# Reassigning which engine empties the two projection PSUM banks, with the free semaphores now counted per bank, and the vector engine's start-up order

A Trainium2 kernel in raw Bass, reviewed for correctness before it was run.

## The reference

~~~python
import numpy as np
import jax
import jax.numpy as jnp
def _softmax(x, axis=-1):
    return jax.nn.softmax(x, axis=axis)
def _gelu(x):
    return jax.nn.gelu(x, approximate=True)
def _silu(x):
    return jax.nn.silu(x)
def _sigmoid(x):
    return jax.nn.sigmoid(x)
def _layernorm(x, axis=-1, eps=1e-05):
    m = jnp.mean(x, axis=axis, keepdims=True)
    v = jnp.var(x, axis=axis, keepdims=True)
    return (x - m) / jnp.sqrt(v + eps)
def _scatter_add(tgt, idx, src, axis=0):
    return tgt.at[idx].add(src)
def _segment_sum(src, seg, n):
    return jax.ops.segment_sum(src, seg, n)
kernel_name = 'mk_xattn_ffn_d1_seqx_r4_8e2e26'
def setup_inputs(seed: int=0):
    np.random.seed(seed)
    _w = jnp.asarray
    def _rec_inputs():
        import jax
        import jax.numpy as jnp
        _rk = jax.random.key(seed)
        x = -0.0003929 + 0.9999 * jax.random.normal(jax.random.fold_in(_rk, 1), (4, 512, 256), jnp.float32)
        _lenS = 512 - jax.random.randint(jax.random.fold_in(_rk, 7), (4,), 0, max(1, 512 // 4) + 1, jnp.int32)
        _lenS2 = 512 - jax.random.randint(jax.random.fold_in(_rk, 8), (4,), 0, max(1, 512 // 4) + 1, jnp.int32)
        _ctx_768P = jax.random.normal(jax.random.fold_in(_rk, 11), (4, 16, 192), jnp.float32)
        _ctx_768c = jax.random.dirichlet(jax.random.fold_in(_rk, 511), 0.3 * jnp.ones((16,), jnp.float32), (4, 512))
        _ctx_768t = jnp.einsum('bsk,bkd->bsd', _ctx_768c, _ctx_768P)
        _ctx_768t = _ctx_768t * jax.lax.rsqrt(jnp.mean(jnp.square(_ctx_768t)) + 1e-12) * 0.953939
        ctx_768 = -7.36909e-05 + 0.999899 * (_ctx_768t + 0.3 * jax.random.normal(jax.random.fold_in(_rk, 611), (4, 512, 192), jnp.float32))
        return (x, ctx_768)
    x, ctx_768 = _rec_inputs()
    def _L0_xattn_setup():
        import jax, jax.numpy as jnp
        import numpy as np
        IMG_DIM, TXT_DIM, HID = (256, 192, 256)
        B, LQ, LK = (8, 512, 512)
        key = jax.random.key(seed)
        ks = jax.random.split(key, 8)
        s_img = 1.0 / np.sqrt(IMG_DIM)
        s_txt = 1.0 / np.sqrt(TXT_DIM)
        return {'image_features': jax.random.normal(ks[0], (B, LQ, IMG_DIM), jnp.float32), 'text_features': jax.random.normal(ks[1], (B, LK, TXT_DIM), jnp.float32), 'Wq': jax.random.uniform(ks[2], (IMG_DIM, HID), jnp.float32, -s_img, s_img), 'bq': jax.random.uniform(ks[3], (HID,), jnp.float32, -s_img, s_img), 'Wk': jax.random.uniform(ks[4], (TXT_DIM, HID), jnp.float32, -s_txt, s_txt), 'bk': jax.random.uniform(ks[5], (HID,), jnp.float32, -s_txt, s_txt), 'Wv': jax.random.uniform(ks[6], (TXT_DIM, HID), jnp.float32, -s_txt, s_txt), 'bv': jax.random.uniform(ks[7], (HID,), jnp.float32, -s_txt, s_txt)}
    _L0_xattn_all = _L0_xattn_setup()
    _L0_xattn_in = {k: v for k, v in _L0_xattn_all.items() if k in ('Wq', 'bq', 'Wk', 'bk', 'Wv', 'bv')}
    del _L0_xattn_all
    def _L0_ffn_setup():
        import jax, jax.numpy as jnp
        import numpy as np
        B, S, H, M, E, K = (4, 512, 256, 1024, 8, 2)
        key = jax.random.key(seed)
        ks = jax.random.split(key, 6)
        x = jax.random.normal(ks[0], (B, S, H), dtype=jnp.float32)
        Wr = jax.random.normal(ks[1], (E, H), dtype=jnp.float32) * (1.0 / np.sqrt(H))
        W1 = jax.random.normal(ks[2], (E, M, H), dtype=jnp.float32) * np.sqrt(2.0 / (H + M))
        b1 = jax.random.normal(ks[3], (E, M), dtype=jnp.float32) * 1e-06
        W2 = jax.random.normal(ks[4], (E, H, M), dtype=jnp.float32) * np.sqrt(2.0 / (H + M))
        b2 = jax.random.normal(ks[5], (E, H), dtype=jnp.float32) * 1e-06
        return {'x': x, 'Wr': Wr, 'W1': W1, 'b1': b1, 'W2': W2, 'b2': b2}
    _L0_ffn_all = _L0_ffn_setup()
    _L0_ffn_in = {k: v for k, v in _L0_ffn_all.items() if k in ('Wr', 'W1', 'b1', 'W2', 'b2')}
    del _L0_ffn_all
    return {'x': x, 'ctx_768': ctx_768, 'L0_xattn_Wq': _L0_xattn_in['Wq'], 'L0_xattn_bq': _L0_xattn_in['bq'], 'L0_xattn_Wk': _L0_xattn_in['Wk'], 'L0_xattn_bk': _L0_xattn_in['bk'], 'L0_xattn_Wv': _L0_xattn_in['Wv'], 'L0_xattn_bv': _L0_xattn_in['bv'], 'L0_ffn_Wr': _L0_ffn_in['Wr'], 'L0_ffn_W1': _L0_ffn_in['W1'], 'L0_ffn_b1': _L0_ffn_in['b1'], 'L0_ffn_W2': _L0_ffn_in['W2'], 'L0_ffn_b2': _L0_ffn_in['b2']}
def reference(x, ctx_768, L0_xattn_Wq, L0_xattn_bq, L0_xattn_Wk, L0_xattn_bk, L0_xattn_Wv, L0_xattn_bv, L0_ffn_Wr, L0_ffn_W1, L0_ffn_b1, L0_ffn_W2, L0_ffn_b2):
    import jax
    import jax.numpy as jnp
    def _L0_xattn_ref(image_features, text_features, Wq, bq, Wk, bk, Wv, bv):
        import jax, jax.numpy as jnp
        import numpy as np
        IMG_DIM, TXT_DIM, HID = (256, 192, 256)
        B, LQ, LK = (8, 512, 512)
        query = jnp.einsum('bqi,ih->bqh', image_features, Wq) + bq
        key = jnp.einsum('bkt,th->bkh', text_features, Wk) + bk
        value = jnp.einsum('bkt,th->bkh', text_features, Wv) + bv
        scale = 1.0 / jnp.sqrt(jnp.asarray(HID, query.dtype))
        scores = jnp.einsum('bqh,bkh->bqk', query, key) * scale
        weights = jax.nn.softmax(scores, axis=-1)
        attended = jnp.einsum('bqk,bkh->bqh', weights, value)
        return attended
    def _L0_ffn_ref(x, Wr, W1, b1, W2, b2):
        import jax, jax.numpy as jnp
        import numpy as np
        B, S, H, M, E, K = (4, 512, 256, 1024, 8, 2)
        logits = jnp.einsum('bsh,eh->bse', x, Wr)
        probs = jax.nn.softmax(logits, axis=-1)
        top_v, top_i = jax.lax.top_k(probs, K)
        top_v = top_v / jnp.sum(top_v, axis=-1, keepdims=True)
        out = jnp.zeros_like(x)
        for e in range(E):
            w_e = jnp.sum(jnp.where(top_i == e, top_v, 0.0), axis=-1)
            h = jnp.einsum('bsh,mh->bsm', x, W1[e]) + b1[e]
            h = jax.nn.gelu(h, approximate=False)
            y = jnp.einsum('bsm,hm->bsh', h, W2[e]) + b2[e]
            out = out + y * w_e[..., None]
        return out
    x = x + _L0_xattn_ref(_layernorm(x, axis=-1), ctx_768, L0_xattn_Wq, L0_xattn_bq, L0_xattn_Wk, L0_xattn_bk, L0_xattn_Wv, L0_xattn_bv)
    x = x + _L0_ffn_ref(_layernorm(x, axis=-1), L0_ffn_Wr, L0_ffn_W1, L0_ffn_b1, L0_ffn_W2, L0_ffn_b2)
    return x
_drawn_inputs = setup_inputs
def setup_inputs(seed=0):
    import zlib
    import numpy as np
    out = dict(_drawn_inputs(seed))
    spreads = {}
    factors = {'L0_xattn_bq': 4.631, 'L0_xattn_bk': 8.0, 'L0_ffn_b1': 8.0, 'L0_ffn_b2': 8.0}
    for name, (base, spread) in spreads.items():
        noise = np.random.default_rng([zlib.crc32(name.encode()), seed]).standard_normal(out[name].shape)
        drawn = base * np.exp(spread * noise) if base else spread * noise
        out[name] = jnp.asarray(drawn.astype(out[name].dtype))
    for name, factor in factors.items():
        out[name] = (out[name] * factor).astype(out[name].dtype)
    return out
~~~

## The kernel before

This version passed the check below.

Parts that the change does not touch are left out, as marked.

~~~python
from contextlib import ExitStack
import concourse.bass as bass
from concourse import mybir
F32 = mybir.dt.float32
ALU = mybir.AluOpType
ACT = mybir.ActivationFunctionType
AX = mybir.AxisListType
P = 128
B, LQ, D = 4, 512, 256
LK, TXT = 512, 192
E, M = 8, 1024
EPS = 1e-5
SCALE = float(D) ** -0.5
QT = LQ // P
KT = LK // P
NT = B * QT
DC = D // P
MC = M // P
TXT2 = TXT - P
F16 = mybir.dt.float16
BF16 = mybir.dt.bfloat16
I32 = mybir.dt.int32
N = NT * P
ROW = D + 4
TR = 2 * P
REGION = TR + N
TILES = (2 * N + E * (TR - 1)) // TR
UNITS = 2 * E
RING = 3
XR = 2
QUARTERS = 4
MQ = MC // QUARTERS
def projection_order():
    order = [("k", 0, 0), ("k", 0, 1)] + [("v", 0, t) for t in range(KT)] + [("xt", 0, 0), ("xt", 0, 1), ("q", 0, 0), ("q", 0, 1)]
    for b in range(B):
        if b:
            order += [("x2t", b - 1, 0), ("x2t", b - 1, 1), ("logits", b - 1, 0)]
        if b + 1 < B:
            order += [("k", b + 1, 0), ("k", b + 1, 1)]
        if b + 1 < B:
            order += [("xt", b + 1, 0), ("xt", b + 1, 1)]
        if b + 1 < B:
            order += [("v", b + 1, t) for t in range(KT)]
        if b + 1 < B:
            order += [("q", b + 1, 0), ("q", b + 1, 1)]
        if b:
            order += [("rank", b - 1, 0)]
    order += [("x2t", B - 1, 0), ("x2t", B - 1, 1), ("logits", B - 1, 0), ("rank", B - 1, 0)]
    return {use: n for n, use in enumerate(order)}
def build(nc, x, ctxT, Wq, bq, Wk, bk, Wv, bv, WrT, W1T, b1, W2T, b2, rows, out):
    uses = projection_order()
    with ExitStack() as ctx:
        def psum(name, shape, dt=F32):
            return ctx.enter_context(nc.psum_tensor(name, shape, dt))
        def sem(name):
            return ctx.enter_context(nc.semaphore(name))
        def sb(name, shape, dt=F32, scope=ctx):
            return scope.enter_context(nc.sbuf_tensor(name, shape, dt))
        w1h = sb("w1h", [P, E, DC * M], F16)
        w1l = sb("w1l", [P, E, DC * M], F16)
        w2h = sb("w2h", [P, E, MC * D], F16)
        w2l = sb("w2l", [P, E, MC * D], F16)
# ... lines 63 to 136 left out
        b2_sb = sm("b2_sb", [P, E, D])
        xt = sm("xt", [P, XR, 2, ROW])
        xh = sm("xh", [P, DC, TR], F16)
        xl = sm("xl", [P, DC, TR], F16)
# ... lines 141 to 147 left out
        moe.close()
        proj = [psum(f"proj{i}", [P, 512]) for i in range(2)]
        s_ps = [psum(f"s_ps{i}", [P, 512]) for i in range(2)]
        t_ps = [psum(f"t_ps{i}", [P, 512]) for i in range(2)]
        o_ps = [psum(f"o_ps{i}", [P, 512]) for i in range(2)]
        h_ps = [s_ps[0], s_ps[1], t_ps[0], t_ps[1]]
        y_ps = o_ps
        xT_ps = proj[0]
        wk_in = sem("wk_in")
        w_in = sem("w_in")
        wr_in = sem("wr_in")
        bk_in = sem("bk_in")
        b_in = sem("b_in")
        x_in = [sem(f"x_in{i}") for i in range(2)]
        ctx_in = sem("ctx_in")
        b2_in = sem("b2_in")
        zeros_set = sem("zeros_set")
        prep = sem("prep")
        consts = sem("consts")
        bqs_ready = sem("bqs_ready")
        b1q_ready = sem("b1q_ready")
        proj_full = sem("proj_full")
        proj_free = [sem("proj_free_act"), sem("proj_free_dve")]
        stats1_ready = sem("stats1_ready")
        stats2_ready = sem("stats2_ready")
        ln_var = sem("ln_var")
        ln_rstd = sem("ln_rstd")
        xn_ready = sem("xn_ready")
        ln2_var = sem("ln2_var")
        ln2_rstd = sem("ln2_rstd")
        xn2_ready = sem("xn2_ready")
        bv_added = sem("bv_added")
        s_full = sem("s_full")
        max_ready = sem("max_ready")
        p_ready = sem("p_ready")
# ... lines 183 to 205 left out
        turned = sem("turned")
        xs_ready = sem("xs_ready")
        h_full = sem("h_full")
        g_ready = sem("g_ready")
        gs_ready = sem("gs_ready")
        y_full = sem("y_full")
        y_ready = sem("y_ready")
        xs_high = sem("xs_high")
        g_high = sem("g_high")
        y_biased = sem("y_biased")
        marked = sem("marked")
        warmed = sem("warmed")
        def unit_tiles(u):
            e = u // 2
            return (w1h[:, e, :], w1l[:, e, :]) if u % 2 == 0 else (w2h[:, e, :], w2l[:, e, :])
        def wait_rows(eng, t, slot):
            eng.wait_ge(xt_in[slot], t * (16 // XR) + (16 - slot * (16 // XR)))
        block = ctx.enter_context(nc.Block())
        @block.sync
        def _(sp):
            def load_unit(u):
                if u >= RING:
                    sp.wait_ge(low_ready, u - RING + 1)
                src = W1T[u // 2] if u % 2 == 0 else W2T[u // 2]
                c = DC if u % 2 == 0 else MC
                sp.dma_start(staged[:, u % RING, :].rearrange("p (c n) -> p c n", c=c),
                             src.rearrange("(c p) n -> p c n", p=P)).then_inc(staged_in[u % RING], 16)
            def load_ctx(b):
                if b:
                    sp.wait_ge(proj_full, uses["v", b - 1, KT - 1] + 1)
                sp.dma_start(ctx_sb[:, 0, :], ctxT[b, 0:P, :]).then_inc(ctx_in, 16)
                sp.dma_start(ctx_sb[0:TXT2, 1, :], ctxT[b, P:TXT, :]).then_inc(ctx_in, 16)
# ... lines 238 to 275 left out
        def _(pool):
# ... lines 277 to 307 left out
            def add_all(u):
                pool.wait_ge(squared, u + 1)
                nc.gpsimd.partition_all_reduce(total[:, u, :], sq[:, u, :], P, bass.bass_isa.ReduceOp.add).then_inc(summed, 1)
            def add_bv(b):
                pool.wait_ge(xn_ready, b + 1)
                for q in range(QT):
                    nc.gpsimd.tensor_tensor(x_sb[:, b % 2, q, :], x_sb[:, b % 2, q, :], bv_sb[:], ALU.add).then_inc(bv_added, 1)
            def send_rows(b, k):
                pool.wait_ge(gate_ready, b + 1)
                for q in range(QT):
                    pool.indirect_dma_start(out=rows, out_offset=bass.IndirectOffsetOnAxis(ap=place[:, b, k, q:q + 1], axis=0),
                                            in_=send[b % 2][:, q, :], in_offset=None).then_inc(sent[b % 2], 16)
            pool.wait_ge(b1q_ready, 1)
            rsqrt(0, 0, ln_var, ln_rstd)
# ... lines 322 to 347 left out
            def scatter(t, u):
                if not isinstance(t, int) or t:
                    pool.wait_ge(added, t * 32)
                for r in range(2):
                    pool.wait_ge(y_ready, t * 2 + (r + 1))
                    pool.sem_inc(half_done, 1)
                    pool.indirect_dma_start(out=out, out_offset=bass.IndirectOffsetOnAxis(ap=idx[:, u, r:r + 1], axis=0),
                                            in_=y2[:, u, r, :], in_offset=None, compute_op=ALU.add).then_inc(added, 16)
            scatter(0, 0)
            with pool.Fori(1, TILES - 1, 2) as t:
# ... lines 358 to 360 left out
        def _(pe):
            pe.wait_ge(wk_in, 32)
            def begin(use):
                n = uses[use]
                if n >= 2:
                    pe.wait_ge(proj_free[n % 2], n // 2)
                return proj[n % 2]
            def taken(use):
                pe.wait_ge(proj_free[uses[use] % 2], uses[use] // 2 + 1)
            part = [P, TXT2]
            def keys(b):
                pe.wait_ge(ctx_in, 32 * (b + 1))
                for c in range(DC):
                    bank = begin(("k", b, c))
                    for t in range(2):
                        i = nc.tensor.matmul(bank[:, 0:LK], wk_sb[0:part[t], t, c * P:(c + 1) * P],
                                             ctx_sb[0:part[t], t, :], start=(t == 0), stop=(t == 1))
                    i.then_inc(proj_full, 1)
            def values(b):
                for k in range(KT):
                    bank = begin(("v", b, k))
                    for t in range(2):
                        i = nc.tensor.matmul(bank[:, 0:D], ctx_sb[0:part[t], t, k * P:(k + 1) * P],
                                             wv_sb[0:part[t], t, :], start=(t == 0), stop=(t == 1))
                    i.then_inc(proj_full, 1)
            def turn_rows(name, b, src):
                for c in range(DC):
                    bank = begin((name, b, c))
                    for q in range(QT):
                        i = nc.tensor.transpose(bank[:, q * P:(q + 1) * P], src[:, q, c * P:(c + 1) * P], ident[:])
                    i.then_inc(proj_full, 1)
            def turn_x(b):
                pe.wait_ge(xn_ready, b + 1)
                turn_rows("xt", b, xn)
            def queries(b):
                taken(("xt", b, 0))
                taken(("xt", b, 1))
                for c in range(DC):
                    bank = begin(("q", b, c))
                    for t in range(DC):
                        i = nc.tensor.matmul(bank[:, 0:LQ], wq_sb[:, t, c * P:(c + 1) * P], normT[:, t, :],
                                             start=(t == 0), stop=(t == DC - 1))
                    i.then_inc(proj_full, 1)
            def scores(b, q):
                n = QT * b + q
# ... lines 406 to 431 left out
            def turn_normal(b):
                pe.wait_ge(xn2_ready, b + 1)
                turn_rows("x2t", b, send[b % 2])
            def logits(b):
                bank = begin(("logits", b, 0))
                taken(("x2t", b, 0))
                taken(("x2t", b, 1))
                for q in range(QT):
                    for c in range(DC):
                        i = nc.tensor.matmul(bank[:, q * E:(q + 1) * E], normT[:, c, q * P:(q + 1) * P],
                                             wr_sb[:, c, :], start=(c == 0), stop=(c == DC - 1))
                i.then_inc(proj_full, 1)
            def ranks(b):
                bank = begin(("rank", b, 0))
# ... lines 446 to 452 left out
                for k in range(QT):
                    i = nc.tensor.matmul(bank[:, n:n + E], ones[:], m[:, k * E:(k + 1) * E], start=False,
                                         stop=(k == QT - 1), skip_group_check=True)
                i.then_inc(proj_full, 1)
            keys(0)
            pe.wait_ge(w_in, 48)
# ... lines 459 to 516 left out
            def second(t, e):
                for chunks in (range(0, MC - MQ), range(MC - MQ, MC)):
                    for r in range(2):
                        if chunks[0] == 0 and (not isinstance(t, int) or t):
                            pe.wait_ge(y_ready, t * 2 + (r - 1))
                        for m in chunks:
# ... lines 523 to 525 left out
                            for k, (l, w) in enumerate(parts):
                                i = nc.tensor.matmul(y_ps[r][:, 0:D], l[:, m, r * P:(r + 1) * P],
                                                     w[:, bass.ds(e, 1), m * D:(m + 1) * D].rearrange("p a n -> p (a n)"),
                                                     start=(m == 0 and k == 0), stop=(m == MC - 1 and k == 2))
                        if chunks[-1] == MC - 1:
                            i.then_inc(y_full, 1)
            def tile(t, nxt):
                e = pe.value_load(expert_of[0:1, bass.ds(t, 1)], min_val=0, max_val=E - 1)
                hidden(t, e)
                if nxt is not None:
                    turn_tile(t + 1, nxt)
                second(t, e)
# ... lines 538 to 541 left out
            with pe.Fori(2, TILES - 2, 2) as t:
                for k in range(2):
                    tile(t + k, (k + 1) % 2)
            tile(TILES - 1, None)
        @block.scalar
        def _(act):
            act.dma_start(bk_sb[:], bk).then_inc(bk_in, 16)
            act.dma_start(bq_sb[:], bq).then_inc(b_in, 16)
            act.dma_start(b1_sb[:], b1).then_inc(b_in, 16)
            act.dma_start(bv_sb[:], bv.partition_broadcast(P)).then_inc(b_in, 16)
            act.wait_ge(bk_in, 16)
            def take(use, out_ap, in_ap, bias=None, scale=1.0):
                n = uses[use]
                if n % 2:
                    return
                act.wait_ge(proj_full, n + 1)
                if bias is None:
                    nc.scalar.activation(out_ap, in_ap, ACT.Copy, scale=scale).then_inc(proj_free[0], 1)
                else:
                    nc.scalar.activation(out_ap, in_ap, ACT.Identity, bias=bias, scale=scale).then_inc(proj_free[0], 1)
            def soft(b, q):
                n = QT * b + q
                act.wait_ge(max_ready, n + 1)
                if n >= 2:
                    act.wait_ge(t_full, n - 1)
                nc.scalar.activation(probs[:, n % 2, :], s_ps[n % 2][:, 0:LK], ACT.Exp, bias=negmax[:, n:n + 1],
                                     accum_out=rowsum[:, n:n + 1]).then_inc(p_ready, 1)
            def take_turned(b, q):
                n = QT * b + q
                act.wait_ge(t_full, n + 1)
                if n >= 2:
                    act.wait_ge(o_full, n - 1)
                nc.scalar.activation(probsT[:, n % 2, :, :].rearrange("p a b -> p (a b)"), t_ps[n % 2][:],
                                     ACT.Copy).then_inc(pt_ready, 1)
            def square(u):
                act.wait_ge(staged_in[u % RING], 16 * (u // RING + 1))
                nc.scalar.activation(unit_tiles(u)[1].bitcast(BF16), staged[:, u % RING, :], ACT.Square,
                                     accum_out=sq[:, u, 0:1]).then_inc(squared, 1)
            def high(u):
                act.wait_ge(scale_ready, u + 1)
                nc.scalar.activation(unit_tiles(u)[0], staged[:, u % RING, :], ACT.Copy,
                                     scale=up[:, u, 0:1].bitcast(F32)).then_inc(high_ready, 1)
            def exps(b):
                act.wait_ge(lz_ready, b + 1)
                nc.scalar.activation(ez[:], rt[:, 0, :, :], ACT.Exp).then_inc(ez_ready, 1)
            def keys(b):
                for c in range(DC):
                    take(("k", b, c), kT[:, c, :], proj[0][:, 0:LK], bias=bk_sb[:, c:c + 1])
            def values(b):
                for k in range(KT):
                    take(("v", b, k), v_sb[:, k, :], proj[0][:, 0:D])
            def queries(b):
                for c in range(DC):
                    take(("q", b, c), qT[:, c, :], proj[0][:, 0:LQ], bias=bqs_sb[:, c:c + 1], scale=SCALE)
            def turned_rows(name, b):
                for c in range(DC):
                    take((name, b, c), normT[:, c, :], proj[0][:])
            def store(b):
                act.wait_ge(x2_ready, QT * (b + 1))
                if b:
                    act.wait_ge(stored, 16 * b)
                act.dma_start(out[b * LQ:(b + 1) * LQ, :].rearrange("(t p) d -> p t d", p=P),
                              x_sb[:, b % 2, :, :]).then_inc(stored, 16)
            def load_x(b):
                act.wait_ge(xn2_ready, b - 1)
                act.wait_ge(stored, 16 * (b - 1))
                act.dma_start(x_sb[:, b % 2, :, :], x[b].rearrange("(t p) d -> p t d", p=P)).then_inc(x_in[b % 2], 16)
            keys(0)
            values(0)
            turned_rows("xt", 0)
            act.wait_ge(bqs_ready, 1)
            queries(0)
            act.wait_ge(consts, 1)
            def take_logits(b):
                take(("logits", b, 0), lg[:].rearrange("p a b -> p (a b)"), proj[0][:, 0:QT * E])
            for b in range(B):
                u = QT * b
                soft(b, 0)
                if b:
                    store(b - 1)
                soft(b, 1)
                if b:
                    turned_rows("x2t", b - 1)
                take_turned(b, 0)
                if b:
                    high(u - 1)
                square(u)
                if b and b + 1 < B:
                    load_x(b + 1)
                soft(b, 2)
                if b:
                    take_logits(b - 1)
                take_turned(b, 1)
                if b:
# ... lines 636 to 638 left out
                if b + 1 < B:
# ... lines 640 to 643 left out
                    high(u + 1)
                    turned_rows("xt", b + 1)
                    square(u + 2)
                    values(b + 1)
# ... lines 648 to 668 left out
            def gelus(t):
                e = act.value_load(expert_of[0:1, bass.ds(t, 1)], min_val=0, max_val=E - 1)
                for s in range(QUARTERS):
                    act.wait_ge(h_full, t * QUARTERS + (s + 1))
                    for m in range(s * MQ, (s + 1) * MQ):
                        i = nc.scalar.activation(g[:, m, :], h_ps[s][:, (m % MQ) * TR:(m % MQ + 1) * TR], ACT.Gelu,
                                                 bias=b1_sb[:, bass.ds(e, 1), m:m + 1].rearrange("p a n -> p (a n)"),
                                                 scale=down[:, bass.ds(e * 2, 1), 0:1].rearrange("p a n -> p (a n)").bitcast(F32))
                    i.then_inc(g_ready, 1)
            gelus(0)
# ... lines 679 to 684 left out
        def _(dve):
# ... lines 686 to 689 left out
                dve.wait_ge(chain, links[0])
            def set_out():
                dve.wait_ge(b_in, 48)
                dve.wait_ge(consts, 1)
                nc.vector.tensor_scalar(bqs_sb[:], bq_sb[:], SCALE, None, ALU.mult).then_inc(bqs_ready, 1)
                link(nc.vector.tensor_tensor(b1q[:], b1_sb[:], b1_sb[:], ALU.mult))
                link(nc.vector.tensor_scalar(b1q[:], b1q[:], 4.0, None, ALU.mult))
                nc.vector.tensor_reduce(sq[:].rearrange("p (e k) c -> p e k c", k=2)[:, :, 0, 1], b1q[:], AX.X,
                                        ALU.add).then_inc(b1q_ready, 1)
                link(nc.vector.tensor_copy(nextrow[:, 0, :], base[:]))
            def take(use, out_ap, in_ap, *ops):
                n = uses[use]
                if n % 2 == 0:
                    return
                dve.wait_ge(proj_full, n + 1)
                if ops:
                    nc.vector.tensor_scalar(out_ap, in_ap, *ops).then_inc(proj_free[1], 1)
                else:
                    nc.vector.tensor_copy(out_ap, in_ap).then_inc(proj_free[1], 1)
            def aggregate(which, b, ready, done):
                dve.wait_ge(ready, QT * (b + 1))
                for q in range(QT):
                    i = nc.vector.bn_aggr(mv[:, which, QT * b + q, :], stats[:, which, QT * b + q, :])
                link(i)
                tiles = slice(QT * b, QT * (b + 1))
                nc.vector.tensor_scalar(vare[:, which, tiles], mv[:, which, tiles, 1], EPS, None, ALU.add).then_inc(done, 1)
            def normal(which, b, q, dst, src):
                n = QT * b + q
                return nc.vector.tensor_scalar(dst, src, mv[:, which, n, 0:1], rstd[:, which, n:n + 1],
                                               ALU.subtract, ALU.mult)
            def ln1_moments(b):
# ... lines 721 to 723 left out
                aggregate(0, b, stats1_ready, ln_var)
            def ln1_apply(b):
                dve.wait_ge(ln_rstd, b + 1)
                if b:
                    dve.wait_ge(proj_full, uses["xt", b - 1, 1] + 1)
                for q in range(QT):
                    i = normal(0, b, q, xn[:, q, :], x_sb[:, b % 2, q, :])
# ... lines 731 to 750 left out
            def residual(b, q):
# ... lines 752 to 755 left out
                nc.vector.scalar_tensor_tensor(out=x_sb[:, b % 2, q, :], in0=o_ps[n % 2][:, 0:D], scalar=rowinv[:, n:n + 1],
                                               in1=x_sb[:, b % 2, q, :], op0=ALU.mult, op1=ALU.add).then_inc(x2_ready, 1)
                dve.wait_ge(x2_ready, n + 1)
                nc.vector.bn_stats(stats[:, 1, n, :], x_sb[:, b % 2, q, :]).then_inc(stats2_ready, 1)
            def scale(u):
                dve.wait_ge(summed, u + 1)
                nc.vector.tensor_scalar(bound[:, u, 0:1], total[:, u, 0:1], 2.0, 2.0 ** -100, ALU.mult, ALU.max)
                link(nc.vector.scalar_tensor_tensor(out=bound[:, u, 1:2], in0=total[:, u, 0:1], scalar=4.0 * D,
                                                    in1=total[:, u, 1:2], op0=ALU.mult, op1=ALU.add))
                link(nc.vector.tensor_scalar(power[:, u, :], bound[:, u, :].bitcast(I32), 24, None, ALU.logical_shift_right))
                link(nc.vector.tensor_scalar(down[:, u, :], power[:, u, :], 2.0 ** 23, 49 * 2.0 ** 23, ALU.mult, ALU.add))
                nc.vector.tensor_scalar(up[:, u, :], power[:, u, :], -2.0 ** 23, 205 * 2.0 ** 23, ALU.mult,
                                        ALU.add).then_inc(scale_ready, 1)
            def low(u):
                dve.wait_ge(high_ready, u + 1)
                hi, lo = unit_tiles(u)
                nc.vector.scalar_tensor_tensor(out=lo, in0=staged[:, u % RING, :], scalar=up[:, u, 0:1].bitcast(F32),
                                               in1=hi, op0=ALU.mult, op1=ALU.subtract).then_inc(low_ready, 1)
            def wide(a):
                return a.unsqueeze(2).to_broadcast([P, QT, E])
            def route_logits(b):
                n = uses["logits", b, 0]
                if n % 2 == 0:
                    dve.wait_ge(proj_free[0], n // 2 + 1)
                link(nc.vector.tensor_reduce(rc[:, 0, :], lg[:], AX.X, ALU.max))
                nc.vector.tensor_tensor(rt[:, 0, :, :], lg[:], wide(rc[:, 0, :]), ALU.subtract).then_inc(lz_ready, 1)
            def route_first(b):
                dve.wait_ge(lz_ready, b + 1)
                link(nc.vector.scalar_tensor_tensor(out=rt[:, 2, :, :], in0=rt[:, 0, :, :], scalar=0.0, in1=rank8[:],
                                                    op0=ALU.is_equal, op1=ALU.mult))
                link(nc.vector.tensor_reduce(rc[:, 4, :], rt[:, 2, :, :], AX.X, ALU.max))
                link(nc.vector.tensor_tensor(rt[:, 3, :, :], rank8[:], wide(rc[:, 4, :]), ALU.is_equal))
            def route_second(b):
                dve.wait_ge(ez_ready, b + 1)
                nc.vector.tensor_reduce(rc[:, 3, :], ez[:], AX.X, ALU.max)
                link(nc.vector.scalar_tensor_tensor(out=rt[:, 4, :, :], in0=rt[:, 3, :, :], scalar=-2.0,
                                                    in1=ez[:], op0=ALU.mult, op1=ALU.add))
                link(nc.vector.tensor_reduce(rc[:, 5, :], rt[:, 4, :, :], AX.X, ALU.max))
                link(nc.vector.tensor_tensor(rt[:, 5, :, :], rt[:, 4, :, :], wide(rc[:, 5, :]), ALU.is_equal))
                link(nc.vector.tensor_tensor(rt[:, 5, :, :], rt[:, 5, :, :], rank8[:], ALU.mult))
                link(nc.vector.tensor_reduce(rc[:, 6, :], rt[:, 5, :, :], AX.X, ALU.max))
                link(nc.vector.tensor_tensor(rt[:, 6, :, :], rank8[:], wide(rc[:, 6, :]), ALU.is_equal))
                nc.vector.tensor_tensor(chosen[:], rt[:, 3, :, :], rt[:, 6, :, :], ALU.add).then_inc(chosen_ready, 1)
            def route_gates(b):
                to = send[b % 2]
                link(nc.vector.tensor_tensor(rc[:, 7, :], rc[:, 3, :], rc[:, 5, :], ALU.add))
                link(nc.vector.reciprocal(rc[:, 8, :], rc[:, 7, :]))
                nc.vector.tensor_tensor(to[:, :, D], rc[:, 3, :], rc[:, 8, :], ALU.mult)
                nc.vector.tensor_tensor(to[:, :, D + 1], rc[:, 5, :], rc[:, 8, :], ALU.mult)
                nc.vector.tensor_copy(to[:, :, D + 2], rc[:, 4, :])
                nc.vector.tensor_copy(to[:, :, D + 3], token[:, QT * b:QT * (b + 1)])
            def route_places(b):
                bank = proj[1]
                dve.wait_ge(proj_full, uses["rank", b, 0] + 1)
                ahead = nextrow[:, b, :].unsqueeze(1).to_broadcast([P, QT, E])
                link(nc.vector.tensor_tensor(rt[:, 7, :, :], bank[:, 0:QT * E].rearrange("p (q e) -> p q e", e=E), ahead, ALU.add))
                nc.vector.tensor_tensor(nextrow[:, b + 1, :], bank[:, QT * E:QT * E + E], nextrow[:, b, :],
                                        ALU.add).then_inc(proj_free[1], 1)
                nc.vector.tensor_tensor(rt[:, 8, :, :], rt[:, 7, :, :], rt[:, 3, :, :], ALU.mult)
                link(nc.vector.tensor_tensor(rt[:, 9, :, :], rt[:, 7, :, :], rt[:, 6, :, :], ALU.mult))
                link(nc.vector.tensor_reduce(rc[:, 9:11, :], rt[:, 8:10, :, :], AX.X, ALU.add))
                nc.vector.tensor_copy(place[:, b, :, :], rc[:, 9:11, :]).then_inc(gate_ready, 1)
            def keys(b):
                for c in range(DC):
                    take(("k", b, c), kT[:, c, :], proj[1][:, 0:LK], bk_sb[:, c:c + 1], None, ALU.add)
            def values(b, chunks=range(KT)):
                for k in chunks:
                    take(("v", b, k), v_sb[:, k, :], proj[1][:, 0:D])
            def queries(b):
                for c in range(DC):
                    take(("q", b, c), qT[:, c, :], proj[1][:, 0:LQ], bq_sb[:, c:c + 1], SCALE, ALU.add, ALU.mult)
            def turned_rows(name, b):
                for c in range(DC):
                    take((name, b, c), normT[:, c, :], proj[1][:])
            def take_logits(b):
                take(("logits", b, 0), lg[:].rearrange("p a b -> p (a b)"), proj[1][:, 0:QT * E])
            ln1_moments(0)
            set_out()
            ln1_apply(0)
            dve.wait_ge(bk_in, 16)
            keys(0)
            values(0)
            turned_rows("xt", 0)
            queries(0)
            for b in range(B):
                u = QT * b
                row_max(b, 0)
                if b >= 2:
                    route_places(b - 2)
                row_max(b, 1)
                if b:
                    turned_rows("x2t", b - 1)
                    low(u - 2)
                row_max(b, 2)
                invert(b, 0)
                scale(u)
                if b:
                    low(u - 1)
                    take_logits(b - 1)
                    route_logits(b - 1)
                residual(b, 0)
                row_max(b, 3)
                invert(b, 1)
                if b + 1 < B:
                    ln1_moments(b + 1)
                    keys(b + 1)
                    ln1_apply(b + 1)
                    residual(b, 1)
                    if b:
                        route_first(b - 1)
                    scale(u + 1)
                    invert(b, 2)
                    invert(b, 3)
                    turned_rows("xt", b + 1)
                    low(u)
                    residual(b, 2)
                    residual(b, 3)
                    values(b + 1, (0, 1))
                    aggregate(1, b, stats2_ready, ln2_var)
                    values(b + 1, (2, 3))
                    scale(u + 2)
                    if b:
                        route_second(b - 1)
                        route_gates(b - 1)
                    ln2_apply(b)
                    queries(b + 1)
                    low(u + 1)
                    scale(u + 3)
            residual(B - 1, 1)
            route_first(B - 2)
            route_second(B - 2)
            invert(B - 1, 2)
            invert(B - 1, 3)
            route_gates(B - 2)
            residual(B - 1, 2)
            route_places(B - 2)
            residual(B - 1, 3)
            aggregate(1, B - 1, stats2_ready, ln2_var)
            scale(UNITS - 3)
            ln2_apply(B - 1)
            turned_rows("x2t", B - 1)
            low(UNITS - 4)
            scale(UNITS - 2)
            take_logits(B - 1)
            route_logits(B - 1)
            route_first(B - 1)
            route_second(B - 1)
            route_gates(B - 1)
            route_places(B - 1)
            low(UNITS - 3)
            low(UNITS - 2)
            scale(UNITS - 1)
            dve.wait_ge(gate_ready, B)
            def per_tile(a):
                return a.unsqueeze(2).to_broadcast([P, TILES, E])
            def per_expert(a):
                return a.unsqueeze(1).to_broadcast([P, TILES, E])
            count, tiles, last, first = (te[:, k, :] for k in range(4))
            link(nc.vector.tensor_tensor(count, nextrow[:, B, :], base[:], ALU.subtract))
            link(nc.vector.tensor_tensor(below, count.unsqueeze(2).to_broadcast([P, E, N // TR]),
                                         steps[:].unsqueeze(1).to_broadcast([P, E, N // TR]), ALU.is_gt))
            link(nc.vector.tensor_reduce(tiles, below, AX.X, ALU.add))
            link(nc.vector.tensor_tensor_scan(last, tiles, none[:], 0.0, ALU.add, ALU.add))
            link(nc.vector.tensor_tensor(first, last, tiles, ALU.subtract))
            link(nc.vector.tensor_tensor(tb[:, 0], per_tile(tile_no[:]), per_expert(last), ALU.is_ge))
            link(nc.vector.tensor_reduce(tv[:, 0, :], tb[:, 0], AX.X, ALU.add))
            link(nc.vector.tensor_scalar(tv[:, 1, :], tv[:, 0, :], float(E - 1), None, ALU.min))
            nc.vector.tensor_copy(expert_of[:], tv[:, 1, :])
            nc.vector.tensor_scalar(rank_of[:], tv[:, 1, :], -1.0, float(E), ALU.mult, ALU.add)
            link(nc.vector.tensor_tensor(tb[:, 1], per_tile(tv[:, 1, :]), per_expert(expert_no[:]), ALU.is_equal))
            link(nc.vector.tensor_tensor(tb[:, 0], tb[:, 1], per_expert(count), ALU.mult))
            link(nc.vector.tensor_reduce(tv[:, 2, :], tb[:, 0], AX.X, ALU.add))
            link(nc.vector.tensor_tensor(tb[:, 0], tb[:, 1], per_expert(first), ALU.mult))
            link(nc.vector.tensor_reduce(tv[:, 3, :], tb[:, 0], AX.X, ALU.add))
            link(nc.vector.tensor_scalar(tv[:, 2, :], tv[:, 2, :], float(TR), None, ALU.subtract))
            link(nc.vector.tensor_tensor(tv[:, 4, :], tile_no[:], tv[:, 3, :], ALU.subtract))
            link(nc.vector.tensor_scalar(tv[:, 4, :], tv[:, 4, :], float(TR), None, ALU.mult))
# ... lines 933 to 947 left out
            def split(t, s, e):
                dve.wait_ge(g_ready, t * QUARTERS + (s + 1))
                m = slice(s * MQ, (s + 1) * MQ)
                by = up[:, bass.ds(e * 2, 1), 1:2].rearrange("p a n -> p (a n)").bitcast(F32)
                nc.vector.tensor_scalar(gh[:, m, :], g[:, m, :], by, None, ALU.mult).then_inc(g_high, 1)
                dve.wait_ge(g_high, t * QUARTERS + (s + 1))
                nc.vector.scalar_tensor_tensor(out=gl[:, m, :], in0=g[:, m, :], scalar=by, in1=gh[:, m, :],
                                               op0=ALU.mult, op1=ALU.subtract).then_inc(gs_ready, 1)
            def mark(t, u, slot):
# ... lines 957 to 962 left out
                nc.vector.scalar_tensor_tensor(out=gates[:, 1, :], in0=choice, scalar=rank, in1=second,
                                               op0=ALU.not_equal, op1=ALU.mult).then_inc(marked, 1)
                nc.vector.tensor_scalar(moved[:, 0, :], lane[:], again[:, bass.ds(t, 1)], None, ALU.is_lt).then_inc(marked, 1)
                nc.vector.tensor_tensor(moved[:, 1, :], spare[:], token_no, ALU.subtract).then_inc(marked, 1)
                dve.wait_ge(marked, t * 6 + 4)
                nc.vector.tensor_tensor(gates[:, 2, :], gates[:, 0, :], gates[:, 1, :], ALU.add).then_inc(marked, 1)
                nc.vector.tensor_tensor(moved[:, 2, :], moved[:, 0, :], moved[:, 1, :], ALU.mult).then_inc(marked, 1)
                dve.wait_ge(marked, t * 6 + 6)
                nc.vector.tensor_tensor(idx[:, u, :], moved[:, 2, :], token_no, ALU.add)
            def result(t, u, r, e):
                dve.wait_ge(y_full, t * 2 + (r + 1))
                nc.vector.scalar_tensor_tensor(out=y1[:, r, :], in0=y_ps[r][:, 0:D], scalar=undo[:, bass.ds(e, 1)],
                                               in1=b2_sb[:, bass.ds(e, 1), :].rearrange("p a n -> p (a n)"),
                                               op0=ALU.mult, op1=ALU.add).then_inc(y_biased, 1)
                dve.wait_ge(y_biased, t * 2 + (r + 1))
                nc.vector.tensor_scalar(y2[:, u, r, :], y1[:, r, :], gates[:, 2, r:r + 1], None, ALU.mult).then_inc(y_ready, 1)
            def tile(t, u, nxt):
                e = dve.value_load(expert_of[0:1, bass.ds(t, 1)], min_val=0, max_val=E - 1)
# ... lines 981 to 995 left out
def kernel(x, ctx_768, L0_xattn_Wq, L0_xattn_bq, L0_xattn_Wk, L0_xattn_bk, L0_xattn_Wv, L0_xattn_bv,
# ... lines 997 to 1019 left out
    args = [nc.dram_tensor(n, a.shape, mybir.dt.from_np(a.dtype), kind="ExternalInput").ap() for n, a in arrays.items()]
    out = nc.dram_tensor("out", (N + TR, D), F32, kind="ExternalOutput").ap()
    rows = nc.dram_tensor("rows", (E * REGION, ROW), F32).ap()
# ... lines 1023 to 1026 left out
~~~

## The change

The two projection banks still alternate by use number, but the engine that empties a bank no longer follows from its parity alone. The scalar engine now takes every transposed block (`xt`, `x2t`) and the logits. The vector engine takes the ranks and the odd key, value and query blocks. `proj_free` becomes one semaphore per bank, raised by whichever engine emptied it, and the vector engine runs `keys(0)` before `ln1_apply(0)` so that the tensor engine gets its second bank back sooner.

~~~diff
--- before.py
+++ after.py
@@ -46,8 +46,10 @@
         if b:
             order += [("rank", b - 1, 0)]
     order += [("x2t", B - 1, 0), ("x2t", B - 1, 1), ("logits", B - 1, 0), ("rank", B - 1, 0)]
     return {use: n for n, use in enumerate(order)}
+def taken_by_vector(use, n):
+    return use[0] == "rank" or (use[0] in ("k", "v", "q") and n % 2 == 1)
 def build(nc, x, ctxT, Wq, bq, Wk, bk, Wv, bv, WrT, W1T, b1, W2T, b2, rows, out):
     uses = projection_order()
     with ExitStack() as ctx:
         def psum(name, shape, dt=F32):
@@ -166,9 +168,9 @@
         consts = sem("consts")
         bqs_ready = sem("bqs_ready")
         b1q_ready = sem("b1q_ready")
         proj_full = sem("proj_full")
-        proj_free = [sem("proj_free_act"), sem("proj_free_dve")]
+        proj_free = [sem(f"proj_free{i}") for i in range(2)]
         stats1_ready = sem("stats1_ready")
         stats2_ready = sem("stats2_ready")
         ln_var = sem("ln_var")
         ln_rstd = sem("ln_rstd")
@@ -214,8 +216,10 @@
         g_high = sem("g_high")
         y_biased = sem("y_biased")
         marked = sem("marked")
         warmed = sem("warmed")
+        def bank_of(*use):
+            return proj[uses[use] % 2]
         def unit_tiles(u):
             e = u // 2
             return (w1h[:, e, :], w1l[:, e, :]) if u % 2 == 0 else (w2h[:, e, :], w2l[:, e, :])
         def wait_rows(eng, t, slot):
@@ -551,15 +555,15 @@
             act.dma_start(bv_sb[:], bv.partition_broadcast(P)).then_inc(b_in, 16)
             act.wait_ge(bk_in, 16)
             def take(use, out_ap, in_ap, bias=None, scale=1.0):
                 n = uses[use]
-                if n % 2:
+                if taken_by_vector(use, n):
                     return
                 act.wait_ge(proj_full, n + 1)
                 if bias is None:
-                    nc.scalar.activation(out_ap, in_ap, ACT.Copy, scale=scale).then_inc(proj_free[0], 1)
+                    nc.scalar.activation(out_ap, in_ap, ACT.Copy, scale=scale).then_inc(proj_free[n % 2], 1)
                 else:
-                    nc.scalar.activation(out_ap, in_ap, ACT.Identity, bias=bias, scale=scale).then_inc(proj_free[0], 1)
+                    nc.scalar.activation(out_ap, in_ap, ACT.Identity, bias=bias, scale=scale).then_inc(proj_free[n % 2], 1)
             def soft(b, q):
                 n = QT * b + q
                 act.wait_ge(max_ready, n + 1)
                 if n >= 2:
@@ -585,18 +589,18 @@
                 act.wait_ge(lz_ready, b + 1)
                 nc.scalar.activation(ez[:], rt[:, 0, :, :], ACT.Exp).then_inc(ez_ready, 1)
             def keys(b):
                 for c in range(DC):
-                    take(("k", b, c), kT[:, c, :], proj[0][:, 0:LK], bias=bk_sb[:, c:c + 1])
+                    take(("k", b, c), kT[:, c, :], bank_of("k", b, c)[:, 0:LK], bias=bk_sb[:, c:c + 1])
             def values(b):
                 for k in range(KT):
-                    take(("v", b, k), v_sb[:, k, :], proj[0][:, 0:D])
+                    take(("v", b, k), v_sb[:, k, :], bank_of("v", b, k)[:, 0:D])
             def queries(b):
                 for c in range(DC):
-                    take(("q", b, c), qT[:, c, :], proj[0][:, 0:LQ], bias=bqs_sb[:, c:c + 1], scale=SCALE)
+                    take(("q", b, c), qT[:, c, :], bank_of("q", b, c)[:, 0:LQ], bias=bqs_sb[:, c:c + 1], scale=SCALE)
             def turned_rows(name, b):
                 for c in range(DC):
-                    take((name, b, c), normT[:, c, :], proj[0][:])
+                    take((name, b, c), normT[:, c, :], bank_of(name, b, c)[:])
             def store(b):
                 act.wait_ge(x2_ready, QT * (b + 1))
                 if b:
                     act.wait_ge(stored, 16 * b)
@@ -612,9 +616,9 @@
             act.wait_ge(bqs_ready, 1)
             queries(0)
             act.wait_ge(consts, 1)
             def take_logits(b):
-                take(("logits", b, 0), lg[:].rearrange("p a b -> p (a b)"), proj[0][:, 0:QT * E])
+                take(("logits", b, 0), lg[:].rearrange("p a b -> p (a b)"), bank_of("logits", b, 0)[:, 0:QT * E])
             for b in range(B):
                 u = QT * b
                 soft(b, 0)
                 if b:
@@ -698,15 +702,15 @@
                                         ALU.add).then_inc(b1q_ready, 1)
                 link(nc.vector.tensor_copy(nextrow[:, 0, :], base[:]))
             def take(use, out_ap, in_ap, *ops):
                 n = uses[use]
-                if n % 2 == 0:
+                if not taken_by_vector(use, n):
                     return
                 dve.wait_ge(proj_full, n + 1)
                 if ops:
-                    nc.vector.tensor_scalar(out_ap, in_ap, *ops).then_inc(proj_free[1], 1)
+                    nc.vector.tensor_scalar(out_ap, in_ap, *ops).then_inc(proj_free[n % 2], 1)
                 else:
-                    nc.vector.tensor_copy(out_ap, in_ap).then_inc(proj_free[1], 1)
+                    nc.vector.tensor_copy(out_ap, in_ap).then_inc(proj_free[n % 2], 1)
             def aggregate(which, b, ready, done):
                 dve.wait_ge(ready, QT * (b + 1))
                 for q in range(QT):
                     i = nc.vector.bn_aggr(mv[:, which, QT * b + q, :], stats[:, which, QT * b + q, :])
@@ -774,10 +778,9 @@
             def wide(a):
                 return a.unsqueeze(2).to_broadcast([P, QT, E])
             def route_logits(b):
                 n = uses["logits", b, 0]
-                if n % 2 == 0:
-                    dve.wait_ge(proj_free[0], n // 2 + 1)
+                dve.wait_ge(proj_free[n % 2], n // 2 + 1)
                 link(nc.vector.tensor_reduce(rc[:, 0, :], lg[:], AX.X, ALU.max))
                 nc.vector.tensor_tensor(rt[:, 0, :, :], lg[:], wide(rc[:, 0, :]), ALU.subtract).then_inc(lz_ready, 1)
             def route_first(b):
                 dve.wait_ge(lz_ready, b + 1)
@@ -804,55 +807,48 @@
                 nc.vector.tensor_tensor(to[:, :, D + 1], rc[:, 5, :], rc[:, 8, :], ALU.mult)
                 nc.vector.tensor_copy(to[:, :, D + 2], rc[:, 4, :])
                 nc.vector.tensor_copy(to[:, :, D + 3], token[:, QT * b:QT * (b + 1)])
             def route_places(b):
-                bank = proj[1]
-                dve.wait_ge(proj_full, uses["rank", b, 0] + 1)
+                n = uses["rank", b, 0]
+                bank = proj[n % 2]
+                dve.wait_ge(proj_full, n + 1)
                 ahead = nextrow[:, b, :].unsqueeze(1).to_broadcast([P, QT, E])
                 link(nc.vector.tensor_tensor(rt[:, 7, :, :], bank[:, 0:QT * E].rearrange("p (q e) -> p q e", e=E), ahead, ALU.add))
                 nc.vector.tensor_tensor(nextrow[:, b + 1, :], bank[:, QT * E:QT * E + E], nextrow[:, b, :],
-                                        ALU.add).then_inc(proj_free[1], 1)
+                                        ALU.add).then_inc(proj_free[n % 2], 1)
                 nc.vector.tensor_tensor(rt[:, 8, :, :], rt[:, 7, :, :], rt[:, 3, :, :], ALU.mult)
                 link(nc.vector.tensor_tensor(rt[:, 9, :, :], rt[:, 7, :, :], rt[:, 6, :, :], ALU.mult))
                 link(nc.vector.tensor_reduce(rc[:, 9:11, :], rt[:, 8:10, :, :], AX.X, ALU.add))
                 nc.vector.tensor_copy(place[:, b, :, :], rc[:, 9:11, :]).then_inc(gate_ready, 1)
             def keys(b):
                 for c in range(DC):
-                    take(("k", b, c), kT[:, c, :], proj[1][:, 0:LK], bk_sb[:, c:c + 1], None, ALU.add)
+                    take(("k", b, c), kT[:, c, :], bank_of("k", b, c)[:, 0:LK], bk_sb[:, c:c + 1], None, ALU.add)
             def values(b, chunks=range(KT)):
                 for k in chunks:
-                    take(("v", b, k), v_sb[:, k, :], proj[1][:, 0:D])
+                    take(("v", b, k), v_sb[:, k, :], bank_of("v", b, k)[:, 0:D])
             def queries(b):
                 for c in range(DC):
-                    take(("q", b, c), qT[:, c, :], proj[1][:, 0:LQ], bq_sb[:, c:c + 1], SCALE, ALU.add, ALU.mult)
-            def turned_rows(name, b):
-                for c in range(DC):
-                    take((name, b, c), normT[:, c, :], proj[1][:])
-            def take_logits(b):
-                take(("logits", b, 0), lg[:].rearrange("p a b -> p (a b)"), proj[1][:, 0:QT * E])
+                    take(("q", b, c), qT[:, c, :], bank_of("q", b, c)[:, 0:LQ], bq_sb[:, c:c + 1], SCALE, ALU.add, ALU.mult)
             ln1_moments(0)
             set_out()
-            ln1_apply(0)
             dve.wait_ge(bk_in, 16)
             keys(0)
+            ln1_apply(0)
             values(0)
-            turned_rows("xt", 0)
             queries(0)
             for b in range(B):
                 u = QT * b
                 row_max(b, 0)
                 if b >= 2:
                     route_places(b - 2)
                 row_max(b, 1)
                 if b:
-                    turned_rows("x2t", b - 1)
                     low(u - 2)
                 row_max(b, 2)
                 invert(b, 0)
                 scale(u)
                 if b:
                     low(u - 1)
-                    take_logits(b - 1)
                     route_logits(b - 1)
                 residual(b, 0)
                 row_max(b, 3)
                 invert(b, 1)
@@ -865,9 +861,8 @@
                         route_first(b - 1)
                     scale(u + 1)
                     invert(b, 2)
                     invert(b, 3)
-                    turned_rows("xt", b + 1)
                     low(u)
                     residual(b, 2)
                     residual(b, 3)
                     values(b + 1, (0, 1))
@@ -892,12 +887,10 @@
             residual(B - 1, 3)
             aggregate(1, B - 1, stats2_ready, ln2_var)
             scale(UNITS - 3)
             ln2_apply(B - 1)
-            turned_rows("x2t", B - 1)
             low(UNITS - 4)
             scale(UNITS - 2)
-            take_logits(B - 1)
             route_logits(B - 1)
             route_first(B - 1)
             route_second(B - 1)
             route_gates(B - 1)
~~~

## The check

The check is the build for the chip, then a run in the instruction-level simulator with its race detector on. The run must end, and the outputs must be finite and agree with the reference within bounds. The ways it can end:

A. it passes
B. a data race: two accesses to the same memory (SBUF, PSUM or DRAM) that nothing orders, a PSUM bank conflict among them
C. a semaphore race: a wait that different increments can meet, or an increment or clear that is not ordered with a wait and can change what the wait sees
D. deadlock or hang: instructions wait on each other for ever, whether the build finds the cycle, the simulator stops, or the run times out
E. NaN or inf turns up in an output or on the way
F. wrong values: finite, but they differ from the reference by more than the check allows
G. a read of memory that was never written or still holds another tile's data, or an access out of bounds
H. the build refuses the kernel: no space, an operand or instruction that the hardware rules do not allow, or a check of the builder such as low-precision accumulation
I. the chip stops the program with an error

## The review, before the run

**Numbering of the uses.** `projection_order()` gives:
- k0 0–1, v0 2–5, xt0 6–7, q0 8–9
- k1 10–11, xt1 12–13, v1 14–17, q1 18–19
- x2t0 20–21, logits0 22, k2 23–24, xt2 25–26, v2 27–30, q2 31–32, rank0 33
- x2t1 34–35, logits1 36, k3 37–38, xt3 39–40, v3 41–44, q3 45–46, rank1 47
- x2t2 48–49, logits2 50, rank2 51, x2t3 52–53, logits3 54, rank3 55

Logits are always even and ranks always odd. The only uses that change engine are therefore the odd `xt` and `x2t` blocks, which move from vector to scalar. Each use is still taken exactly once, because both `take` functions test the same `taken_by_vector`. Each bank still ends at 28 increments.

**`proj_free` with two incrementing engines (least trusted).** Bank 0 is in fact raised by the scalar engine alone. Bank 1 is raised by both.
- A take of use n waits `proj_full >= n + 1`. The tensor engine raises that only after `begin` waited `proj_free[n % 2] >= n // 2`.
- Example: vector frees 5 (third increment), `begin(7)` waits 3, scalar frees 7 (fourth), `begin(9)` waits 4, vector frees 9.
- The increments are thus totally ordered through the tensor engine, and no count can be reached by a different set of increments.
- `taken(("xt", 1, 1))` waits 7 when later increments may already be in. `begin` of use 15 had waited for the same 7, so the wait hides nothing.
- `route_logits` waits on bank 0 as before, since n is always even.

**Banks.** `bank_of` uses the same parity as `begin`. `route_places` uses `proj[n % 2]`, which is `proj[1]` for 33, 47, 51 and 55. Reads and the next write of a bank stay serialised.

**`normT`.** The scalar engine now writes both halves. Earlier readers (`queries`, `logits`) precede the transposes in tensor order, so `proj_full` covers the overwrite. Later readers wait with `taken` on both halves.

**Waits the vector engine lost.** Each removed `turned_rows` carried a wait on `proj_full`.
- xt0: `queries(0)` waits for a later count immediately afterwards.
- x2t(b-1): `low`, `row_max`, `invert` and `scale` in between do not touch `normT` or `send`. `route_logits` then waits for the logits.
- xt(b+1): `low` waits on `high_ready`. The values wait on their own counts.
- Reuse of `send[b % 2]` in `ln2_apply(b)`: `route_places(b - 2)` has already waited for rank b-2, which follows x2t(b-2). Its columns D onward are separate from the normalised part.
- Reuse of `xn` has its explicit `proj_full` wait in `ln1_apply`.
- `nextrow` across batches still passes through bank 1's free count, the tensor engine and `proj_full`.

**Deadlock.** The scalar engine gains one wait beside each one it already had.
- Use 21 needs 19, freed by vector `queries(1)`, which does not depend on that scalar take.
- Uses 35 and 49 need ranks 33 and 47. Those are freed by `route_places(b - 2)`, which the vector engine runs before `row_max(b, 1)`. The scalar engine reaches x2t only after `soft(b, 1)`, which waits for that maximum.
- Use 53 needs 51, freed before `ln2_apply(B - 1)`.
- Uses 13, 25 and 39 need vector `keys(b + 1)`, which stands before the `ln1_apply(b + 1)` that transposes of that batch need anyway.
- At start-up, `keys(0)` needs only `wk`, `ctx` and `bk`. Then `ln1_apply(0)` precedes `values(0)`, and nothing before `turn_x(0)` needs `xn`.

**Numerics and build.** A scalar Copy from PSUM was already used for the even transposed blocks. The biases and scales of k and q keep their engine by parity. The removed vector helpers have no remaining shown call.

**Not visible.** The scalar tail, the SBUF reuse by the expert phase and any other wait on `proj_free` are left out. The counts they would see are unchanged. `normT` writes reach the later phase through logits3 and rank3.

Chances: A 85%, B 4%, C 4%, D 3%, E 0.5%, F 1.5%, G 0.5%, H 1%, I 0.5%.

Forecast: A

## The result

The version passed the check.

## Why

**The split is total.** Both `take` functions test the same `taken_by_vector(use, n)`, one negated, so each key, value, query, transpose and logits block is emptied once. Ranks are emptied by `route_places`. Counted from `projection_order()`, logits are uses 22, 36, 50 and 54, and ranks are 33, 47, 51 and 55. Only the odd `xt` and `x2t` blocks therefore change engine.

**The count per bank stays exact.** The 56 uses alternate banks, so each bank receives 28 increments. Bank 0 is raised by the scalar engine alone and bank 1 by both.
- On bank 1 the vector engine frees use 5, the third increment. `begin` of use 7 waits `pe.wait_ge(proj_free[n % 2], n // 2)`, which is 3.
- The scalar engine can take use 7 only after `act.wait_ge(proj_full, n + 1)`. Use 9 then waits for 4.
- Successive increments are thus ordered through the tensor engine, although two engines make them.

Had the scalar `take` kept `.then_inc(proj_free[0], 1)`, bank 1 would stand at 3 after uses 1, 3 and 5. `taken(("xt", 0, 1))` waits for 4 before use 9 is issued, so the tensor engine would hang (not run).

**The operand follows the bank.** `bank_of` uses the parity of `begin`. Had `turned_rows` kept `proj[0]`, `normT[:, 1, :]` would have received chunk 0 of `xt` for batch 0. For batch 1, use 14 may write bank 0 once use 12 is freed, so that read would also have raced (not run).

**`normT`.** The tensor engine issues its earlier readers before the transposes, so the `proj_full` count of a transpose covers the overwrite. Later readers wait with `taken` on both halves.

**Waits that went away with the vector helpers.** The vector engine no longer has its own wait for the `x2t` count before it reuses `send[b % 2]`. `route_places(b - 2)` stands earlier in the same batch and waits for rank b-2, which follows that transpose. `xn` keeps `dve.wait_ge(proj_full, uses["xt", b - 1, 1] + 1)`.

**Who waits for whom.**
- Vector `queries(1)` frees use 19, which use 21 needs. `route_places(b - 2)` stands before `row_max(b, 1)`, and the scalar engine reaches `x2t` only after `soft(b, 1)`.
- In the other direction, value uses 15, 27 and 41 now need `xt` uses 13, 25 and 39 freed by the scalar engine. The scalar engine runs `high(u + 1)` just before `turned_rows("xt", b + 1)`. The `scale(u + 1)` it needs stands before vector `values(b + 1, (0, 1))`.
- At start-up `keys(0)` needs no `xn`. Moving `queries(0)` ahead of `ln1_apply(0)` would hang, because use 9 follows transposes that wait for `xn_ready` (not run).

**Not settled.** The pass shows that the parts left out fit, among them the scalar tail and the scalar lines before `turned_rows("xt", b + 1)`, but not how. No time is shown, so whether the second bank comes back sooner is open.

## On a chip

The Trainium skill's "PSUM — Partial Sum Buffer" says that two engines on one bank and quadrant at once raise `PSUM_COLLISION` and that colliding reads mostly return wrong data. By the code, the hand-overs of bank 1 between scalar and vector are ordered by increments attached to the reading instructions, so none is expected. No chip run or timing is shown.

## The review in hindsight

The forecast was right. The deciding step was writing out all 56 use numbers. That showed which blocks change engine, that bank 0 has a single incrementing engine, and that on bank 1 each increment is separated from the next by a `begin` and a `proj_full` wait. It named the shared counter as the least trusted place and closed it with real counts. It also looked for the waits that vanished with the removed helpers, and found the one behind each reuse of `send` and `xn`.

One real gap lies in the deadlock part. It says "The scalar engine gains one wait beside each one it already had." and traces only that direction. The vector engine's waits also change: for example uses 15, 27 and 41, all odd value blocks, need bank 1 back from uses 13, 25 and 39, which the scalar engine now empties. Before the change the vector engine freed those itself. The visible order of `scale(u + 1)`, `high(u + 1)`, `turned_rows("xt", b + 1)` and `values(b + 1, (0, 1))` goes most of the way. Some scalar lines just before are left out, and for those the run decides.

## What to carry to other kernels

When buffers change consumer, number every use and check that exactly one engine takes each, that operand and free semaphore follow the same rule, and that each counter still reaches the same total. For a counter raised by two engines, check that no count waited for can be reached by a different set of increments, for example because a common third engine orders each increment before the next can happen. A removed consumer also removes its waits, so look for what now covers each buffer those waits protected. Trace new dependencies in both directions between the old and the new consumer.
